# A change to a kernel

A Trainium2 kernel in Tile. Each change is traced through the code before it is run; then its result is given, and at the end why.

## The kernel

This version passes the check below.

~~~python
from contextlib import ExitStack
import concourse.bass as bass
import concourse.tile as tile
from concourse import mybir
from concourse.masks import make_identity
from concourse._compat import with_exitstack
F32 = mybir.dt.float32
I32 = mybir.dt.int32
AF = mybir.ActivationFunctionType
ALU = mybir.AluOpType
AX = mybir.AxisListType
PSUM = bass.MemoryType.PSUM
P = 128
S = 512
D = 256
H = 16
DH = 16
FF = 768
NT = S // P
NC = D // P
NF = FF // P
HALF = 32
NG = 4
WIN = P + 2 * HALF
W = NG + WIN
KC = W // 2
STARTS = [min(max(P * t - HALF, 0), S - WIN) for t in range(NT)]
SCALE = 0.25
DEQUANT = 1.0 / 127.0
EPS = 1e-5
MASKED = -1.0e30
C_PAR = 0
C_HEAD = C_PAR + 2
C_PERM = C_HEAD + 8
C_COS = C_PERM + P
C_SIN = C_COS + S
C_MASK = C_SIN + S
C_ALL = C_MASK + NT * W
G_MASK = 0
G_DIAG = G_MASK + NT * W
G_SEL = G_DIAG + D
G_ALL = G_SEL + NG
U = 64
NU = S // U
KP = HALF + S + HALF
SCORES = "scores"
SCORES_SLOT = 2.6
B_SLOTS = 89.0
A_WORK = 50.0
F_WORK = 31.0
SWAP = [i ^ 1 for i in range(32)]
@with_exitstack
def kernel_body(
    ctx: ExitStack,
    tc: tile.TileContext,
    x: bass.AP,
    wq: bass.AP,
    wk: bass.AP,
    wv: bass.AP,
    wo: bass.AP,
    bqk: bass.AP,
    bv: bass.AP,
    bo: bass.AP,
    wqkv: bass.AP,
    wout: bass.AP,
    bout: bass.AP,
    w_gate: bass.AP,
    w_up: bass.AP,
    w_down: bass.AP,
    c_all: bass.AP,
    c_glob: bass.AP,
    c_spread: bass.AP,
    out: bass.AP,
):
    nc = tc.nc
    B = x.shape[0]
    const = ctx.enter_context(tc.tile_pool(name="const", bufs=1))
    xpool = ctx.enter_context(tc.tile_pool(name="xpool", bufs=4))
    w1 = ctx.enter_context(tc.tile_pool(name="w1", bufs=1))
    w2 = ctx.enter_context(tc.tile_pool(name="w2", bufs=2))
    w3 = ctx.enter_context(tc.tile_pool(name="w3", bufs=3))
    ps_s = ctx.enter_context(tc.tile_pool(name="ps_s", bufs=1, space=PSUM))
    ps_y = ctx.enter_context(tc.tile_pool(name="ps_y", bufs=1, space=PSUM))
    ps_u = ctx.enter_context(tc.tile_pool(name="ps_u", bufs=3, space=PSUM))
    def load_x(b):
        t = xpool.tile([P, NT, D], F32, tag="x", name=f"x_{b}")
        nc.sync.dma_start(t, x[b].rearrange("(t p) d -> p t d", p=P))
        return t
    x_next = load_x(0)
    ident = const.tile([P, P], F32, tag="ident", name="ident")
    make_identity(nc, ident)
    masks = const.tile([P, C_PERM], F32, tag="masks", name="masks")
    nc.scalar.dma_start(masks, c_all[:, 0:C_PERM])
    perm = w1.tile([P, P], F32, tag="db", name="perm")
    nc.scalar.dma_start(perm, c_all[:, C_PERM : C_PERM + P])
    cos = const.tile([P, S], F32, tag="cos", name="cos")
    nc.scalar.dma_start(cos, c_all[:, C_COS : C_COS + S])
    sins = const.tile([P, S], F32, tag="sins", name="sins")
    nc.scalar.dma_start(sins, c_all[:, C_SIN : C_SIN + S])
    cglob = const.tile([H * NG, G_ALL - G_DIAG], F32, tag="cglob", name="cglob")
    nc.scalar.dma_start(cglob, c_glob[:, G_DIAG:G_ALL])
    par_mask = masks[:, C_PAR : C_PAR + 2]
    head_mask = masks[:, C_HEAD : C_HEAD + 8]
    g_diag = cglob[:, 0:D]
    g_sel = cglob[:, D : D + NG]
    def load_w(ap, name, n=NC):
        t = const.tile([P, n, ap.shape[1]], F32, tag=name, name=name)
        nc.sync.dma_start(t, ap.rearrange("(c p) e -> p c e", p=P))
        return t
    wq_sb = load_w(wq, "wq_sb")
    wk_sb = load_w(wk, "wk_sb")
    wv_sb = load_w(wv, "wv_sb")
    wo_sb = load_w(wo, "wo_sb")
    bqk_sb = const.tile([P, 2, NC], F32, tag="bqk_sb", name="bqk_sb")
    nc.scalar.dma_start(bqk_sb, bqk)
    bv_sb = const.tile([P, NC], F32, tag="bv_sb", name="bv_sb")
    nc.scalar.dma_start(bv_sb, bv.rearrange("(c p) -> p c", p=P))
    bias_sb = {}
    for name, ap in (("bo", bo), ("bout", bout)):
        t = const.tile([P, D], F32, tag=name, name=name)
        nc.scalar.dma_start(t, ap.partition_broadcast(P))
        bias_sb[name] = t
    sign = const.tile([P, 1], F32, tag="sign", name="sign")
    nc.vector.tensor_reduce(sign, perm, AX.X, ALU.add, negate=True)
    nc.vector.tensor_scalar(sins, sins, sign, None, ALU.mult)
    mask3 = const.tile([P, 3, P], F32, tag="mask3", name="mask3")
    nc.gpsimd.memset(mask3, 0.0)
    for i in range(2):
        rows = mask3[U * i : U * i + U]
        for low in (True, False):
            nc.gpsimd.affine_select(
                out=rows,
                in_=rows,
                pattern=[[0, 3], [1 if low else -1, P]],
                compare_op=ALU.is_ge,
                fill=MASKED,
                base=0 if low else 2 * HALF,
                channel_multiplier=-1 if low else 1,
            )
    nc.gpsimd.memset(mask3[0:U, 0, 0 : HALF + NG], MASKED)
    nc.gpsimd.memset(mask3[U:P, 2, P - HALF : P], MASKED)
    def dequant(ap, name, n, by):
        raw = w1.tile([P, n, ap.shape[1]], I32, tag="ht", name=f"raw_{name}")
        nc.sync.dma_start(raw, ap.rearrange("(c p) e -> p c e", p=P))
        t = const.tile([P, n, ap.shape[1]], F32, tag=name, name=name)
        nc.vector.tensor_scalar(t, raw, by, None, ALU.mult)
        return t
    wg_sb = dequant(w_gate, "wg_sb", NC, DEQUANT)
    wu_sb = dequant(w_up, "wu_sb", NC, DEQUANT)
    wd_sb = dequant(w_down, "wd_sb", NF, 0.5 * DEQUANT)
    wqkv_sb = load_w(wqkv, "wqkv_sb")
    wout_sb = load_w(wout, "wout_sb")
    neg_half = const.tile([P, NT], F32, tag="neg_half", name="neg_half")
    nc.gpsimd.memset(neg_half, -0.5)
    va = const.tile([P, NT, H // 2, 3, DH], F32, tag="va", name="va")
    vb = const.tile([P, NT, H // 2, 3, DH], F32, tag="vb", name="vb")
    vw = [const.tile([P, NT, H // 2, 3, DH], F32, tag=f"vw{i}", name=f"vw{i}") for i in range(2)]
    kp = const.tile([P, NC, KP], F32, tag="kp", name="kp")
    for t in (va, vb, *vw, kp):
        nc.gpsimd.memset(t, 0.0)
    ps = ps_u.tile([P, S], F32, tag="u", name="ps_bo")
    for kc in range(NC):
        nc.tensor.matmul(
            ps[:, :D],
            bv_sb[:, kc : kc + 1].to_broadcast([P, P]),
            wo_sb[:, kc, :],
            start=(kc == 0),
            stop=(kc == NC - 1),
        )
    nc.vector.tensor_tensor(bias_sb["bo"], bias_sb["bo"], ps[:, :D], ALU.add)
    def normalize(xt, tag):
        stats = w2.tile([P, NT, 6], F32, tag="stats", name=f"stats_{tag}")
        mv = w2.tile([P, NT, 2], F32, tag="mv", name=f"mv_{tag}")
        for t in range(NT):
            nc.vector.bn_stats(stats[:, t, :], xt[:, t, :])
            nc.vector.bn_aggr(mv[:, t, :], stats[:, t, :])
        rstd = w2.tile([P, NT], F32, tag="rstd", name=f"rstd_{tag}")
        nc.gpsimd.tensor_scalar(rstd, mv[:, :, 1], EPS, None, ALU.add)
        nc.gpsimd.tensor_tensor(rstd, rstd, neg_half, ALU.pow)
        xn = w1.tile([P, NT, D], F32, tag="xn", name=f"xn_{tag}")
        for t in range(NT):
            nc.vector.tensor_scalar(
                xn[:, t, :],
                xt[:, t, :],
                mv[:, t, 0:1],
                rstd[:, t : t + 1],
                ALU.subtract,
                ALU.mult,
            )
        return xn
    def turned(xn, tag):
        xnt = w2.tile([P, NC, S], F32, tag="xnt", name=f"xnt_{tag}")
        for c in range(NC):
            ps = ps_u.tile([P, S], F32, tag="u", name=f"lt_{tag}_{c}")
            for t in range(NT):
                nc.tensor.transpose(
                    ps[:, t * P : (t + 1) * P], xn[:, t, c * P : (c + 1) * P], ident
                )
            if c == 0:
                nc.vector.tensor_copy(xnt[:, c, :], ps)
            else:
                nc.scalar.copy(xnt[:, c, :], ps)
        return xnt
    def add_bias(xt, name):
        nc.gpsimd.tensor_tensor(
            xt, xt, bias_sb[name].unsqueeze(1).to_broadcast([P, NT, D]), ALU.add
        )
    def project_out(xt, t, y_of, w_sb, n, tag):
        po = ps_u.tile([P, S], F32, tag="u", name=f"po_{tag}_{t}")
        for c in range(n):
            nc.tensor.matmul(
                po[:, :D], y_of(c), w_sb[:, c, :], start=(c == 0), stop=(c == n - 1)
            )
        nc.vector.tensor_tensor(xt[:, t, :], xt[:, t, :], po[:, :D], ALU.add)
    def values(dst, xnt, w_sb, lo, tag):
        for t in range(NT):
            ps = ps_u.tile([P, S], F32, tag="u", name=f"psv_{tag}_{t}")
            for kc in range(NC):
                nc.tensor.matmul(
                    ps[:, :D],
                    xnt[:, kc, t * P : (t + 1) * P],
                    w_sb[:, kc, lo : lo + D],
                    start=(kc == 0),
                    stop=(kc == NC - 1),
                )
            src = ps[:, :D].rearrange("p (g two d) -> p g two d", two=2, d=DH)
            if t % 2:
                nc.vector.tensor_copy(dst[:, t, :, 0::2, :], src)
            else:
                nc.scalar.copy(dst[:, t, :, 0::2, :], src)
            yield 0.9
    def channels(xnt, w_sb, lo, tag):
        ps = ps_u.tile([P, S], F32, tag="u", name=f"psc_{tag}")
        for kc in range(NC):
            nc.tensor.matmul(
                ps, w_sb[:, kc, lo : lo + P], xnt[:, kc, :], start=(kc == 0), stop=(kc == NC - 1)
            )
        return ps
    def by_channel(rden, n, pool, tag, name):
        rdc = pool.tile([P, n, H, DH], F32, tag=tag, name=name)
        nc.gpsimd.tensor_copy(rdc, rden.unsqueeze(3).to_broadcast([P, n, H, DH]))
        return rdc.rearrange("p n h d -> p n (h d)")
    def split_heads(dst, src, oc):
        for par in range(2):
            nc.vector.tensor_scalar(
                dst[:, par, oc, :], src, par_mask[:, par : par + 1], None, ALU.mult
            )
    def window_attention(b, xt, xnt):
        add_bias(xt, "bo")
        q = [w3.tile([P, S], F32, tag="tmp", name=f"q_{b}_{oc}") for oc in range(NC)]
        qp = w1.tile([P, 2, NC, S], F32, tag="qa", name=f"qa_{b}")
        for oc in range(NC):
            ps = channels(xnt, wk_sb, oc * P, f"ka{b}_{oc}")
            nc.scalar.activation(
                kp[:, oc, HALF : HALF + S], ps, AF.Identity, bias=bqk_sb[:, 1, oc : oc + 1]
            )
            ps = channels(xnt, wq_sb, oc * P, f"qa{b}_{oc}")
            nc.scalar.activation(q[oc], ps, AF.Identity, bias=bqk_sb[:, 0, oc : oc + 1])
            split_heads(qp, q[oc], oc)
            yield 3.6
        yield from values(va, xnt, wv_sb, 0, f"a{b}")
        nc.sync.dma_start(vw[0][HALF:P], va[0 : P - HALF])
        nc.sync.dma_start(vw[0][0:HALF, 1:NT], va[P - HALF : P, 0 : NT - 1])
        nc.sync.dma_start(vw[1][0 : P - HALF], va[HALF:P])
        nc.sync.dma_start(vw[1][P - HALF : P, 0 : NT - 1], va[0:HALF, 1:NT])
        kg = w1.tile([P, NC, 8, NG], F32, tag="kg", name=f"kg_{b}")
        for oc in range(NC):
            nc.gpsimd.tensor_tensor(
                kg[:, oc],
                kp[:, oc, HALF : HALF + NG].unsqueeze(1).to_broadcast([P, 8, NG]),
                head_mask.unsqueeze(2).to_broadcast([P, 8, NG]),
                ALU.mult,
            )
        sgp = ps_u.tile([P, NT, H * NG], F32, tag="u", name=f"sgp_{b}")
        for t in range(NT):
            for oc in range(NC):
                nc.tensor.matmul(
                    sgp[:, t, oc * 32 : oc * 32 + 32],
                    q[oc][:, t * P : (t + 1) * P],
                    kg[:, oc],
                    start=True,
                    stop=True,
                )
        sg = w1.tile([P, NT, 4, NC, 2 * NG], F32, tag="sg", name=f"sg_{b}")
        for oc in range(NC):
            nc.vector.tensor_copy(
                sg[:, :, :, oc, :],
                sgp[:, :, oc * 32 : oc * 32 + 32].rearrange("p t (j m) -> p t j m", j=4),
            )
        xg = w1.tile([P, NC, H, NG], F32, tag="xg", name=f"xg_{b}")
        nc.gpsimd.tensor_copy(xg, xnt[:, :, 0:NG].unsqueeze(2).to_broadcast([P, NC, H, NG]))
        vg_ps = ps_u.tile([P, S], F32, tag="u", name=f"vgp_{b}")
        for kc in range(NC):
            nc.tensor.matmul(
                vg_ps[: H * NG, :D],
                xg[:, kc],
                wv_sb[:, kc, :],
                start=(kc == 0),
                stop=(kc == NC - 1),
            )
        vg = w1.tile([H * NG, D], F32, tag="vg", name=f"vg_{b}")
        nc.vector.tensor_tensor(vg, vg_ps[: H * NG, :D], g_diag, ALU.mult)
        glob = global_queries(b, q)
        next(glob)
        yield 3.0
        def scores(t):
            mask = mask3[:, 0 if t == 0 else 2 if t == NT - 1 else 1, :]
            sc = w2.tile([P, 4, NC, 2, P + NG], F32, tag="sc", name=f"sc_{b}_{t}")
            flat = sc.rearrange("p j c two w -> p (j c two) w")
            small = w2.tile([P, 2, H], F32, tag="small", name=f"sm_{b}_{t}")
            rden = w2.tile([P, 1, H], F32, tag="rden_a", name=f"rda_{b}_{t}")
            kept[t] = sc, rden
            nc.vector.tensor_copy(
                flat[:, :, P:], sg[:, t].rearrange("p j c (two n) -> p (j c two) n", two=2)
            )
            ps = ps_s.tile([P, 4, NC, 2, P], F32, tag="s", name=f"sa_{b}_{t}")
            for oc in range(NC):
                for par in range(2):
                    for half in range(2):
                        for j in range(4):
                            rows = slice(32 * j, 32 * j + 32)
                            u = 2 * t + half
                            nc.tensor.matmul(
                                ps[U * half : U * half + U, j, oc, par, :],
                                qp[rows, par, oc, u * U : (u + 1) * U],
                                kp[rows, oc, u * U : u * U + P],
                                start=True,
                                stop=True,
                            )
            nc.vector.tensor_tensor(
                flat[:, :, 0:P],
                ps.rearrange("p j c two w -> p (j c two) w"),
                mask.unsqueeze(1).to_broadcast([P, H, P]),
                ALU.add,
            )
            for hs in (slice(0, H // 2), slice(H // 2, H)):
                part = flat[:, hs, :]
                nc.vector.tensor_reduce(small[:, 0, hs], part, AX.X, ALU.max, negate=True)
                nc.gpsimd.tensor_tensor(
                    part,
                    part,
                    small[:, 0, hs].unsqueeze(2).to_broadcast([P, H // 2, P + NG]),
                    ALU.add,
                )
                nc.scalar.activation(part, part, AF.Exp, scale=SCALE)
                nc.vector.tensor_reduce(small[:, 1, hs], part, AX.X, ALU.add)
            nc.vector.reciprocal(
                rden[:, 0, :].rearrange("p (c j two) -> p j c two", c=NC, j=4),
                small[:, 1, :].rearrange("p (j c two) -> p j c two", c=NC, j=4),
            )
        def weighted(t, at_last=None):
            sc, rden = kept.pop(t)
            pg_ps = ps_u.tile([P, S], F32, tag="u", name=f"pgp_{b}_{t}")
            pq = w2.tile([P, H * NG], F32, tag="pq", name=f"pq_{b}_{t}")
            for oc in range(NC):
                nc.gpsimd.tensor_copy(
                    pq[:, oc * 32 : oc * 32 + 32].rearrange("p (j two n) -> p j two n", j=4, n=NG),
                    sc[:, :, oc, :, P:],
                )
            nc.tensor.transpose(pg_ps[: H * NG, :P], pq, ident)
            rdc = by_channel(rden, 1, w1, "rdc", f"rdca_{b}_{t}")
            for oc in range(NC):
                nc.tensor.transpose(
                    pg_ps[:, (1 + oc) * P : (2 + oc) * P],
                    rdc[:, 0, oc * P : (oc + 1) * P],
                    ident,
                )
            pg = w2.tile([P, 1 + NC, P], F32, tag="pg", name=f"pgs_{b}_{t}")
            nc.vector.tensor_copy(pg[: H * NG, 0, :], pg_ps[: H * NG, :P])
            nc.scalar.copy(pg[:, 1:, :], pg_ps[:, P : 3 * P])
            db = pg[:, 1:, :]
            parts = [(oc, par) for oc in range(NC) for par in range(2)]
            pts = []
            def turn(oc, par):
                ps = ps_u.tile([P, 4, P], F32, tag="u", name=f"tp_{b}_{t}_{oc}_{par}")
                for j in range(4):
                    nc.tensor.transpose(ps[:, j, :], sc[:, j, oc, par, 0:P], ident)
                pt = w3.tile([P, 4, P], F32, tag="pt", name=f"pt_{b}_{t}_{oc}_{par}")
                if par:
                    nc.vector.tensor_copy(pt, ps)
                else:
                    nc.scalar.copy(pt, ps)
                pts.append(pt)
            turn(*parts[0])
            yield 1.2
            y_ps = ps_u.tile([P, NC, P], F32, tag="u", name=f"ya_{b}_{t}")
            for n, (oc, par) in enumerate(parts):
                if n == 0:
                    for c in range(NC):
                        nc.tensor.matmul(
                            y_ps[:, c, :],
                            vg[:, c * P : (c + 1) * P],
                            pg[: H * NG, 0, :],
                            start=(c == 0),
                            stop=False,
                            skip_group_check=True,
                        )
                for half in range(2):
                    for j in range(4):
                        nc.tensor.matmul(
                            y_ps[32 * j : 32 * j + 32, oc, U * half : U * half + U],
                            vw[half][:, t, 4 * oc + j, par : par + 2, :],
                            pts[n][:, j, U * half : U * half + U],
                            start=False,
                            stop=True,
                            skip_group_check=True,
                        )
                if n + 1 < len(parts):
                    turn(*parts[n + 1])
                if n == 2 and at_last:
                    at_last()
                if n + 1 < len(parts):
                    yield 1.4
            yt = w2.tile([P, NC, P], F32, tag="yta", name=f"yt_{b}_{t}")
            nc.vector.tensor_tensor(yt, y_ps, db, ALU.mult)
            if t == 0:
                nc.scalar.copy(yt[:, :, 0:NG], kept["glob"])
            kept[t] = yt
        def finish(t):
            yt = kept.pop(t)
            project_out(xt, t, lambda c: yt[:, c, :], wo_sb, NC, f"a{b}")
            yield 0.9
        kept = {}
        yield SCORES
        scores(0)
        yield 0.0
        next(glob)
        yield 0.5
        next(glob)
        yield 2.0
        for t in range(NT):
            if t + 1 < NT:
                yield SCORES
                scores(t + 1)
                yield 0.0
            yield from weighted(t, (lambda: kept.update(glob=next(glob))) if t == 0 else None)
            yield 1.4
            if t:
                yield from finish(t - 1)
        yield from finish(NT - 1)
    def global_queries(b, q):
        R = H * NG
        qg = w1.tile([P, NC, 8, NG], F32, tag="qg", name=f"qg_{b}")
        ps = ps_u.tile([P, S], F32, tag="u", name=f"gq_{b}")
        for oc in range(NC):
            nc.gpsimd.tensor_tensor(
                qg[:, oc],
                q[oc][:, 0:NG].unsqueeze(1).to_broadcast([P, 8, NG]),
                head_mask.unsqueeze(2).to_broadcast([P, 8, NG]),
                ALU.mult,
            )
            nc.tensor.matmul(
                ps[32 * oc : 32 * oc + 32, :],
                qg[:, oc],
                kp[:, oc, HALF : HALF + S],
                start=True,
                stop=True,
            )
        gp = w3.tile([R, S], F32, tag="tmp", name=f"gp_{b}")
        small = w1.tile([R, 4], F32, tag="gsmall", name=f"gsm_{b}")
        nc.vector.tensor_reduce(small[:, 0:1], ps[:R, :], AX.X, ALU.max)
        nc.vector.tensor_scalar(small[:, 1:2], small[:, 0:1], -SCALE, None, ALU.mult)
        nc.scalar.activation(
            gp, ps[:R, :], AF.Exp, bias=small[:, 1:2], scale=SCALE, accum_out=small[:, 2:3]
        )
        nc.vector.reciprocal(small[:, 3:4], small[:, 2:3])
        yield
        tp = ps_u.tile([P, NT, R], F32, tag="u", name=f"tg_{b}")
        for c in range(NT):
            nc.tensor.transpose(tp[:, c, :], gp[:, c * P : (c + 1) * P], ident[:R, :R])
        pg = w1.tile([P, NT, R], F32, tag="pgq", name=f"pgq_{b}")
        nc.scalar.copy(pg, tp)
        yield
        og = ps_u.tile([P, S], F32, tag="u", name=f"og_{b}")
        for c in range(NT):
            nc.tensor.matmul(
                og[:R, :D],
                pg[:, c, :],
                va[:, c, :, 0::2, :],
                start=(c == 0),
                stop=(c == NT - 1),
            )
        om = w1.tile([R, D], F32, tag="om", name=f"om_{b}")
        nc.vector.scalar_tensor_tensor(
            om, og[:R, :D], small[:, 3:4], g_diag, ALU.mult, ALU.mult
        )
        yield
        yp = ps_u.tile([P, NC, NG], F32, tag="u", name=f"yg_{b}")
        for oc in range(NC):
            nc.tensor.matmul(
                yp[:, oc, :], om[:, oc * P : (oc + 1) * P], g_sel, start=True, stop=True
            )
        yg = w1.tile([P, NC, NG], F32, tag="yg", name=f"ygs_{b}")
        nc.vector.tensor_copy(yg, yp)
        yield yg
    def feed_forward(b, xt, xnt, tag, between=lambda f: None):
        ht = w1.tile([P, NF, S], F32, tag="ht", name=f"ht_{tag}{b}")
        for f in range(NF):
            gate = channels(xnt, wg_sb, f * P, f"g{tag}{b}_{f}")
            th = w3.tile([P, S], F32, tag="tmp", name=f"th_{tag}{b}_{f}")
            nc.scalar.activation(th, gate, AF.Tanh, scale=0.5)
            nc.vector.scalar_tensor_tensor(th, th, 1.0, gate, ALU.add, ALU.mult)
            yield 1.7
            up = channels(xnt, wu_sb, f * P, f"u{tag}{b}_{f}")
            nc.vector.tensor_tensor(ht[:, f, :], th, up, ALU.mult)
            between(f)
            yield 1.7
        for t in range(NT):
            project_out(
                xt, t, lambda c: ht[:, c, t * P : (t + 1) * P], wd_sb, NF, f"{tag}{b}"
            )
            yield 2.6
    def rotary_attention(b, xt, xnt):
        add_bias(xt, "bout")
        yield 2.0
        yield from values(vb, xnt, wqkv_sb, 2 * D, f"b{b}")
        def rotated(dst, src, t1):
            nc.vector.stream_shuffle(t1, src, SWAP)
            nc.gpsimd.tensor_tensor(dst, src, cos, ALU.mult)
            nc.vector.tensor_tensor(t1, t1, sins, ALU.mult)
            nc.vector.tensor_tensor(dst, dst, t1, ALU.add)
        qp = w1.tile([P, 2, NC, S], F32, tag="qb", name=f"qb_{b}")
        qr = w1.tile([P, 2, NC, S], F32, tag="qr", name=f"qr_{b}")
        kt = w1.tile([P, NC, S], F32, tag="kt", name=f"kt_{b}")
        kr = w1.tile([P, NC, S], F32, tag="kr", name=f"kr_{b}")
        for oc in range(NC):
            tmp = w2.tile([P, 4, S], F32, tag="ptb", name=f"tmpb_{b}_{oc}")
            qt, qrt = tmp[:, 0, :], tmp[:, 1, :]
            ps = channels(xnt, wqkv_sb, oc * P, f"qb{b}_{oc}")
            nc.scalar.copy(qt, ps)
            split_heads(qp, qt, oc)
            rotated(qrt, qt, tmp[:, 2, :])
            split_heads(qr, qrt, oc)
            yield 1.5
            ps = channels(xnt, wqkv_sb, D + oc * P, f"kb{b}_{oc}")
            nc.scalar.copy(kt[:, oc, :], ps)
            rotated(kr[:, oc, :], kt[:, oc, :], tmp[:, 3, :])
            yield 1.5
        den = w1.tile([P, NT, H], F32, tag="den", name=f"den_{b}")
        for oc in range(NC):
            for par in range(2):
                for t in range(NT):
                    ps = ps_s.tile([P, 4, S], F32, tag="s", name=f"dn_{b}_{oc}_{par}_{t}")
                    for j in range(4):
                        rows = slice(32 * j, 32 * j + 32)
                        nc.tensor.matmul(
                            ps[:, j, :],
                            qp[rows, par, oc, t * P : (t + 1) * P],
                            kt[rows, oc, :],
                            start=True,
                            stop=True,
                        )
                    for j in range(4):
                        h = 8 * oc + 2 * j + par
                        nc.scalar.activation(
                            ps[:, j, :],
                            ps[:, j, :],
                            AF.Exp,
                            scale=SCALE,
                            accum_out=den[:, t, h : h + 1],
                        )
                    yield 3.2
        rden = w1.tile([P, NT, H], F32, tag="rden", name=f"rden_{b}")
        nc.vector.reciprocal(rden, den)
        db = w1.tile([P, NC, S], F32, tag="db", name=f"db_{b}")
        rdc = by_channel(rden, NT, w2, "ptb", f"rdcb_{b}")
        def turn_den(oc):
            bp = ps_u.tile([P, S], F32, tag="u", name=f"dbp_{b}_{oc}")
            for t in range(NT):
                nc.tensor.transpose(
                    bp[:, t * P : (t + 1) * P], rdc[:, t, oc * P : (oc + 1) * P], ident
                )
            nc.scalar.copy(db[:, oc, :], bp)
        yt = db
        strips = [slice(32 * j, 32 * j + 32) for j in range(4)]
        y_of = {}
        def numerators(oc, segments):
            tag = f"{b}_{oc}_{segments[0][0]}_{segments[0][1]}"
            ps = ps_s.tile([P, 4, S], F32, tag="s", name=f"nm_{tag}")
            for c, par, at in segments:
                n = S - c * P
                for j, rows in enumerate(strips):
                    nc.tensor.matmul(
                        ps[:, j, at : at + n],
                        kr[rows, oc, c * P : (c + 1) * P],
                        qr[rows, par, oc, c * P :],
                        start=True,
                        stop=True,
                    )
            pt = w2.tile([P, 4, S], F32, tag="ptb", name=f"ptb_{tag}")
            nc.scalar.activation(pt, ps, AF.Exp, scale=SCALE)
            for _, _, at in segments:
                nc.gpsimd.affine_select(
                    out=pt[:, :, at : at + P],
                    in_=pt[:, :, at : at + P],
                    pattern=[[0, 4], [1, P]],
                    compare_op=ALU.is_ge,
                    fill=0.0,
                    base=0,
                    channel_multiplier=-1,
                )
            return pt
        def products(oc, segments, pt):
            if oc not in y_of:
                y_of[oc] = ps_y.tile([P, S], F32, tag="y", name=f"yb_{b}_{oc}"), set()
            y_ps, seen = y_of[oc]
            for c, par, at in segments:
                n = S - c * P
                seen.add((c, par))
                for j, rows in enumerate(strips):
                    nc.tensor.matmul(
                        y_ps[rows, c * P :],
                        vb[:, c, 4 * oc + j, par : par + 2, :],
                        pt[:, j, at : at + n],
                        start=len(seen) == 1,
                        stop=len(seen) == 2 * NT,
                    )
            if len(seen) == 2 * NT:
                nc.vector.tensor_tensor(yt[:, oc, :], y_ps, db[:, oc, :], ALU.mult)
        fits = [[(0, 0, 0)], [(0, 1, 0)]]
        fits += [[(1, par, 0), (3, par, S - P)] for par in range(2)]
        fits += [[(2, 0, 0), (2, 1, S // 2)]]
        groups = [(oc, segments) for oc in range(NC) for segments in fits]
        pts = []
        for i, g in enumerate(groups):
            if i == 1:
                turn_den(0)
                turn_den(1)
            pts.append(numerators(*g))
            if i:
                products(*groups[i - 1], pts[i - 1])
            yield 2.0
        products(*groups[-1], pts[-1])
        yield 1.5
        for t in range(NT):
            project_out(
                xt, t, lambda c: yt[:, c, t * P : (t + 1) * P], wout_sb, NC, f"b{b}"
            )
            yield 1.0
    def chain(*parts):
        for p in parts:
            yield from p
    def store(b):
        nc.sync.dma_start(out[b].rearrange("(t p) d -> p t d", p=P), xs[b])
        yield 0.0
    def alone(work):
        for _ in work:
            pass
    def side_by_side(lead, lead_len, *streams):
        total = lead_len + NT * SCORES_SLOT * (len(streams) > 1)
        streams = [[0.0, *s, None] for s in streams]
        at = 0.0
        while True:
            waiting = [s for s in streams if s[3] == SCORES and s[0] <= at / total]
            if waiting:
                s = waiting[0]
                s[3] = None
                next(s[1])
                at += SCORES_SLOT
            else:
                step = next(lead, None)
                if step is None:
                    break
                at += step
            for s in streams:
                while s[0] < at / total and s[3] != SCORES:
                    step = next(s[1], None)
                    if step is None:
                        s[0] = 9.0
                    elif step == SCORES:
                        s[3] = SCORES
                    else:
                        s[0] += step / s[2]
        for s in streams:
            alone(s[1])
    xs = {0: x_next, 1: load_x(1)}
    xn = {}
    xnt = {}
    def norm(stage, b):
        xn[stage] = normalize(xs[b], f"{stage}{b}")
    def turn(stage, b):
        xnt[stage] = turned(xn[stage], f"{stage}{b}")
    def local(b, wait=0.0, rest=0.0):
        yield wait
        norm("a", b)
        yield 4.0
        turn("a", b)
        yield from window_attention(b, xs[b], xnt["a"])
        norm("f", b)
        yield 4.0
        turn("f", b)
        yield rest
    def rotary(b):
        turn("b", b)
        yield from rotary_attention(b, xs[b], xnt["b"])
    def feeds(b):
        if b + 1 < B:
            yield from feed_forward(b + 1, xs[b + 1], xnt["f"], "f")
        if b:
            norm("h", b - 1)
            yield 3.0
            turn("h", b - 1)
            yield from feed_forward(b - 1, xs[b - 1], xnt["h"], "h")
            yield from store(b - 1)
    with tc.manual_schedule(engines={mybir.EngineType.PE}):
        alone(local(0))
        side_by_side(
            feed_forward(0, xs[0], xnt["f"], "f"), F_WORK, (local(1), A_WORK)
        )
        for b in range(B):
            norm("b", b)
            if b + 2 < B:
                xs[b + 2] = load_x(b + 2)
            streams = []
            if b + 2 < B:
                wait, rest = 0.14 * A_WORK, 0.04 * A_WORK
                streams.append((local(b + 2, wait, rest), A_WORK + wait + rest))
            streams.append((feeds(b), F_WORK * ((b + 1 < B) + (b > 0)) + 3.0 * (b > 0)))
            side_by_side(rotary(b), B_SLOTS, *streams)
        norm("h", B - 1)
        turn("h", B - 1)
        alone(chain(feed_forward(B - 1, xs[B - 1], xnt["h"], "h"), store(B - 1)))
def _constants():
    import numpy as np
    p = np.arange(P)
    c_all = np.zeros((P, C_ALL), np.float32)
    for par in range(2):
        c_all[:, C_PAR + par] = (p // DH) % 2 == par
    for h in range(P // DH):
        c_all[:, C_HEAD + h] = p // DH == h
    even = p[p % 2 == 0]
    c_all[even + 1, C_PERM + even] = -1.0
    c_all[even, C_PERM + even + 1] = 1.0
    i = ((p % DH) // 2).astype(np.float32)
    theta = np.power(np.float32(10000.0), np.float32(-2.0) * (i - np.float32(1.0)) / np.float32(DH))
    ang = np.arange(S, dtype=np.float32)[None, :] * theta.astype(np.float32)[:, None]
    c_all[:, C_COS : C_COS + S] = np.cos(ang)
    c_all[:, C_SIN : C_SIN + S] = np.sin(ang)
    c_glob = np.zeros((H * NG, G_ALL), np.float32)
    seen = 0
    for t in range(NT):
        key = STARTS[t] + np.arange(WIN)
        query = P * t + p
        window = np.abs(query[:, None] - key[None, :]) <= HALF
        first = np.broadcast_to(t > 0, (P, NG))
        ok = np.concatenate([first, window | (key < NG)[None, :]], axis=1)
        at = C_MASK + t * W
        c_all[:, at : at + W] = np.where(ok, 0.0, MASKED)
        new = np.concatenate([np.zeros(NG, bool), key >= seen])
        c_glob[:, G_MASK + t * W : G_MASK + (t + 1) * W] = np.where(new, 0.0, MASKED)
        seen = STARTS[t] + WIN
    r = np.arange(H * NG)
    c_glob[:, G_DIAG : G_DIAG + D] = (np.arange(D) // DH)[None, :] == (r // NG)[:, None]
    c_glob[:, G_SEL : G_SEL + NG] = np.arange(NG)[None, :] == (r % NG)[:, None]
    c_spread = (np.arange(D) // DH)[None, :] == np.arange(H)[:, None]
    return c_all, c_glob, c_spread.astype(np.float32)
def kernel(**inputs):
    import numpy as np
    import concourse.bacc as bacc
    from concourse.bass_utils import run_bass_kernel_spmd
    a = {k.removeprefix("L0_"): np.asarray(v) for k, v in inputs.items()}
    c_all, c_glob, c_spread = _constants()
    cols = lambda v: v.reshape(NC, P).T
    sent = {
        "x": a["attn_a_x"],
        "wq": a["attn_a_Wq"].T,
        "wk": a["attn_a_Wk"].T,
        "wv": a["attn_a_Wv"].T,
        "wo": a["attn_a_Wo"].T,
        "bqk": np.stack([cols(a["attn_a_bq"]), cols(a["attn_a_bk"])], axis=1),
        "bv": a["attn_a_bv"],
        "bo": a["attn_a_bo"],
        "wqkv": a["attn_b_Wqkv"],
        "wout": a["attn_b_Wout"],
        "bout": a["attn_b_bout"],
        "w_gate": a["ffn_w_gate"].T,
        "w_up": a["ffn_w_up"].T,
        "w_down": a["ffn_w_down"].T,
        "c_all": c_all,
        "c_glob": c_glob,
        "c_spread": c_spread,
    }
    nc = bacc.Bacc("TRN2", target_bir_lowering=False, num_devices=1)
    arrays, args = {}, []
    for name, v in sent.items():
        v = np.ascontiguousarray(v)
        arrays[f"in_{name}_dram"] = v
        args.append(
            nc.dram_tensor(
                f"in_{name}_dram", v.shape, mybir.dt.from_np(v.dtype), kind="ExternalInput"
            ).ap()
        )
    args.append(
        nc.dram_tensor("out_0_dram", sent["x"].shape, F32, kind="ExternalOutput").ap()
    )
    with tile.TileContext(nc) as tc:
        kernel_body(tc, *args)
    r = run_bass_kernel_spmd(nc, [arrays], core_ids=[0])
    return r.results[0]["out_0_dram"]
~~~

## The check

Each version is built for the chip and then run in the instruction-level simulator with its race detector on. The run must end, and the outputs must be finite and agree with the reference within bounds. A version can fail by a data race, a semaphore race, a deadlock, NaN or inf, wrong values, a read of memory that it has not written, or a refusal by the build. The simulator fills memory that was never written with NaN and refuses most reads of bytes that still belong to an earlier tile. Tile gives a tile its slot at its first write; tiles of one tag take their slots in the order in which the code first writes them, while other ready work may be reordered; a deadlock over slots is found when the kernel is built. The race detector takes semaphore waits and drains, with what follows from them, as order. Queue order serves between TensorE's matmuls and transposes, except in the row-tile case below; on another engine it does not order a compute instruction's write after an earlier compute instruction's read, whatever the distance. It also counts as data races, when nothing orders them, two engines on one PSUM bank and 32-partition quadrant, reads included; two matmuls from different row tiles of one tiling mode into one bank and quadrant; and two Pool instructions in which different Q7 cores both read or both write the same 16 partitions, the cores being counted from each operand's start partition. A wait on an engine's compute instruction covers its earlier compute instructions. Most reads of SBUF or PSUM bytes last written under another tensor's name are refused, padding included.

## Change 1, to the kernel above

~~~diff
--- before.py
+++ after.py
@@ -44,10 +44,10 @@
 NU = S // U
 KP = HALF + S + HALF
 SCORES = "scores"
-SCORES_SLOT = 2.6
-B_SLOTS = 89.0
-A_WORK = 50.0
-F_WORK = 31.0
+SCORES_SLOT = 2.8
+B_SLOTS = 94.0
+A_WORK = 48.0
+F_WORK = 32.4
 SWAP = [i ^ 1 for i in range(32)]
 @with_exitstack
 def kernel_body(
@@ -257,7 +257,7 @@
             ps = channels(xnt, wq_sb, oc * P, f"qa{b}_{oc}")
             nc.scalar.activation(q[oc], ps, AF.Identity, bias=bqk_sb[:, 0, oc : oc + 1])
             split_heads(qp, q[oc], oc)
-            yield 3.6
+            yield 3.5
         yield from values(va, xnt, wv_sb, 0, f"a{b}")
         nc.sync.dma_start(vw[0][HALF:P], va[0 : P - HALF])
         nc.sync.dma_start(vw[0][0:HALF, 1:NT], va[P - HALF : P, 0 : NT - 1])
@@ -302,7 +302,7 @@
         nc.vector.tensor_tensor(vg, vg_ps[: H * NG, :D], g_diag, ALU.mult)
         glob = global_queries(b, q)
         next(glob)
-        yield 3.0
+        yield 4.0
         def scores(t):
             mask = mask3[:, 0 if t == 0 else 2 if t == NT - 1 else 1, :]
             sc = w2.tile([P, 4, NC, 2, P + NG], F32, tag="sc", name=f"sc_{b}_{t}")
@@ -382,7 +382,7 @@
                     nc.scalar.copy(pt, ps)
                 pts.append(pt)
             turn(*parts[0])
-            yield 1.2
+            yield 0.9
             y_ps = ps_u.tile([P, NC, P], F32, tag="u", name=f"ya_{b}_{t}")
             for n, (oc, par) in enumerate(parts):
                 if n == 0:
@@ -410,7 +410,7 @@
                 if n == 2 and at_last:
                     at_last()
                 if n + 1 < len(parts):
-                    yield 1.4
+                    yield 1.6 if n == 0 else 1.3
             yt = w2.tile([P, NC, P], F32, tag="yta", name=f"yt_{b}_{t}")
             nc.vector.tensor_tensor(yt, y_ps, db, ALU.mult)
             if t == 0:
@@ -427,14 +427,14 @@
         next(glob)
         yield 0.5
         next(glob)
-        yield 2.0
+        yield 3.7
         for t in range(NT):
             if t + 1 < NT:
                 yield SCORES
                 scores(t + 1)
                 yield 0.0
             yield from weighted(t, (lambda: kept.update(glob=next(glob))) if t == 0 else None)
-            yield 1.4
+            yield 0.8
             if t:
                 yield from finish(t - 1)
         yield from finish(NT - 1)
@@ -500,11 +500,11 @@
             th = w3.tile([P, S], F32, tag="tmp", name=f"th_{tag}{b}_{f}")
             nc.scalar.activation(th, gate, AF.Tanh, scale=0.5)
             nc.vector.scalar_tensor_tensor(th, th, 1.0, gate, ALU.add, ALU.mult)
-            yield 1.7
+            yield 1.75
             up = channels(xnt, wu_sb, f * P, f"u{tag}{b}_{f}")
             nc.vector.tensor_tensor(ht[:, f, :], th, up, ALU.mult)
             between(f)
-            yield 1.7
+            yield 1.75
         for t in range(NT):
             project_out(
                 xt, t, lambda c: ht[:, c, t * P : (t + 1) * P], wd_sb, NF, f"{tag}{b}"
@@ -559,7 +559,7 @@
                             scale=SCALE,
                             accum_out=den[:, t, h : h + 1],
                         )
-                    yield 3.2
+                    yield 3.4
         rden = w1.tile([P, NT, H], F32, tag="rden", name=f"rden_{b}")
         nc.vector.reciprocal(rden, den)
         db = w1.tile([P, NC, S], F32, tag="db", name=f"db_{b}")
@@ -629,7 +629,7 @@
             pts.append(numerators(*g))
             if i:
                 products(*groups[i - 1], pts[i - 1])
-            yield 2.0
+            yield 2.2
         products(*groups[-1], pts[-1])
         yield 1.5
         for t in range(NT):
@@ -647,32 +647,38 @@
         for _ in work:
             pass
     def side_by_side(lead, lead_len, *streams):
+        work = sum(s[1] for s in streams)
+        streams = [[s[2], (s[3] - s[2]) / s[1], s[0], None] for s in streams]
         total = lead_len + NT * SCORES_SLOT * (len(streams) > 1)
-        streams = [[0.0, *s, None] for s in streams]
-        at = 0.0
+        per_slot = work / total
+        at, budget = 0.0, 0.0
         while True:
             waiting = [s for s in streams if s[3] == SCORES and s[0] <= at / total]
             if waiting:
-                s = waiting[0]
-                s[3] = None
-                next(s[1])
-                at += SCORES_SLOT
+                waiting[0][3] = None
+                next(waiting[0][2])
+                step = SCORES_SLOT
             else:
                 step = next(lead, None)
                 if step is None:
                     break
-                at += step
-            for s in streams:
-                while s[0] < at / total and s[3] != SCORES:
-                    step = next(s[1], None)
-                    if step is None:
-                        s[0] = 9.0
-                    elif step == SCORES:
-                        s[3] = SCORES
-                    else:
-                        s[0] += step / s[2]
+            at += step
+            budget += step * per_slot
+            while budget > 0.0:
+                able = [s for s in streams if s[3] is None and s[0] <= at / total + 0.1]
+                if not able:
+                    break
+                s = min(able, key=lambda s: s[0])
+                step = next(s[2], None)
+                if step is None:
+                    streams.remove(s)
+                elif step == SCORES:
+                    s[3] = SCORES
+                else:
+                    s[0] += step * s[1]
+                    budget -= step
         for s in streams:
-            alone(s[1])
+            alone(s[2])
     xs = {0: x_next, 1: load_x(1)}
     xn = {}
     xnt = {}
@@ -680,16 +686,14 @@
         xn[stage] = normalize(xs[b], f"{stage}{b}")
     def turn(stage, b):
         xnt[stage] = turned(xn[stage], f"{stage}{b}")
-    def local(b, wait=0.0, rest=0.0):
-        yield wait
+    def local(b):
         norm("a", b)
-        yield 4.0
+        yield 1.0
         turn("a", b)
         yield from window_attention(b, xs[b], xnt["a"])
         norm("f", b)
-        yield 4.0
+        yield 1.0
         turn("f", b)
-        yield rest
     def rotary(b):
         turn("b", b)
         yield from rotary_attention(b, xs[b], xnt["b"])
@@ -698,14 +702,14 @@
             yield from feed_forward(b + 1, xs[b + 1], xnt["f"], "f")
         if b:
             norm("h", b - 1)
-            yield 3.0
+            yield 1.0
             turn("h", b - 1)
             yield from feed_forward(b - 1, xs[b - 1], xnt["h"], "h")
             yield from store(b - 1)
     with tc.manual_schedule(engines={mybir.EngineType.PE}):
         alone(local(0))
         side_by_side(
-            feed_forward(0, xs[0], xnt["f"], "f"), F_WORK, (local(1), A_WORK)
+            feed_forward(0, xs[0], xnt["f"], "f"), F_WORK, (local(1), A_WORK, 0.0, 1.0)
         )
         for b in range(B):
             norm("b", b)
@@ -713,9 +717,8 @@
                 xs[b + 2] = load_x(b + 2)
             streams = []
             if b + 2 < B:
-                wait, rest = 0.14 * A_WORK, 0.04 * A_WORK
-                streams.append((local(b + 2, wait, rest), A_WORK + wait + rest))
-            streams.append((feeds(b), F_WORK * ((b + 1 < B) + (b > 0)) + 3.0 * (b > 0)))
+                streams.append((local(b + 2), A_WORK, 0.12, 0.95))
+            streams.append((feeds(b), F_WORK * ((b + 1 < B) + (b > 0)), 0.0, 1.0))
             side_by_side(rotary(b), B_SLOTS, *streams)
         norm("h", B - 1)
         turn("h", B - 1)
~~~

### Trace

1. Hunks in order.
- Constants: `SCORES_SLOT` 2.8, `B_SLOTS` 94.0, `A_WORK` 48.0, `F_WORK` 32.4. Only the order of generator steps moves.
- `window_attention` yields: 3.5, 4.0, 0.9, 1.6/1.3, 3.7, 0.8. They shift where other streams enter, so they touch tags `tmp`, `u`, `s`, `xnt`, `xn` by order only.
- `feed_forward` yields: 1.75. Tags `tmp`, `ht`, `u`.
- `rotary_attention` yields: 3.4 in denominators, 2.2 in numerators. Tags `s`, `ptb`, `u`, `y`.
- `side_by_side`: a stream becomes `[pos, rate, generator, flag]`. A budget replaces the position test, and a lookahead of 0.1 is added.
- `local`: the initial wait and the final rest are gone, and 4.0 becomes 1.0 between norm and turn. `feeds`: 3.0 becomes 1.0.
- Calls: `(local(b + 2), A_WORK, 0.12, 0.95)` and `(feeds(b), ..., 0.0, 1.0)`.

2. Scheduler fields. `s[1]` in the incoming tuple is the work and `s[2]`, `s[3]` are start and end. The new list holds start, `(end-start)/work`, generator, None. `next(waiting[0][2])`, `next(s[2], None)` and `alone(s[2])` all index the generator. `streams.remove(s)` happens while `able` is a separate list, and it compares s with s by identity first. When a SCORES flag is pending, `able` excludes it. The mechanism runs; `len(streams) > 1` is evaluated after the rebuild with the same count.

3. Does PE order equal code order? `tc.manual_schedule(engines={mybir.EngineType.PE})` wraps all streams, so TensorE instructions stay in the order of the `next` calls. Copies and elementwise work on other engines can move, TensorE work cannot. Any shared tag must therefore see the old readers of one of its slots on PE before a PE instruction that depends on the new tile.

4. The tightest such tag is `xnt`: `w2.tile([P, NC, S], F32, tag="xnt")`, bufs=2. Allocation order: a(0), f(0), a(1), f(1), then b(0), then a(2) when B >= 3.
For the first `side_by_side` (one stream, lead `feed_forward(0)`), f(0) and a(1) are live. f(1) comes only after all of window attention on batch 1, whose last PE readers of a(1) are the `vg_ps` chain's operand copy and the projections, all far earlier. f(1) gets a(1)'s slot. That call is clean.

5. Call b=0 with B >= 3. `norm("b", 0)` precedes it. The first lead step is `turn("b", 0)`, since no stream has a SCORES flag. b(0) takes the slot of f(0), whose readers are finished. Live now: f(1), for `feed_forward(1)`, and b(0), for `rotary_attention(0)`. Question: can `turn("a", 2)` come before one of them is finished on PE?

6. Numbers for b=0. Feeds work is 32.4 * (1 + 0) = 32.4, local 48, work 80.4. total = 94 + 4*2.8 = 105.2. per_slot = 0.7643. Rates: feeds 1/32.4 = 0.03086, local 0.83/48 = 0.01729.
- Lead yields 2.0: at 2.0, budget 1.529. Local 0.12 > 0.119, not able. Feeds step 1: budget -0.221, pos 0.054.
- values t=0: at 2.9, budget 0.466. Feeds step 2: -1.284, pos 0.108.
- t=1: at 3.8, budget -0.596.
- t=2: at 4.7, budget 0.092. Feeds 0.108 is below local 0.12. Feeds step 3: -1.658, pos 0.162.
- t=3: at 5.6, budget -0.970.
- oc=0 q: at 7.1, budget 0.176. Local 0.12 <= 0.0675+0.1 and is the minimum. It runs `norm("a", 2)`: budget -0.824, pos 0.1373.
- oc=0 k: at 8.6, budget 0.323. Local 0.1373 is below feeds 0.162, so local runs again.

7. What that second local step issues. After `yield 1.0` comes `turn("a", b)`, then `window_attention` up to its first `yield 3.5`. This is one uninterrupted `next`. On PE it puts the transposes lt_a2_0, lt_a2_1, then `channels(xnt, wk_sb, ...)`, whose matmul reads `xnt[:, kc, :]` of a(2). That matmul needs `nc.vector.tensor_copy(xnt[:, c, :], ps)`, the first write of a(2), which needs an `xnt` slot.

8. Who still holds the slots at at=8.6? Rotary has issued values and oc=0 q and k only. Its oc=1 calls, `channels(xnt, wqkv_sb, oc * P, ...)` and `channels(xnt, wqkv_sb, D + oc * P, ...)`, read b(0) and lie later on PE. Feeds has done three steps: gate 0, up 0, gate 1. Its up 1 and later `channels(xnt, wu_sb, ...)` read f(1), also later on PE. Both slots have readers behind the a(2) projection in the fixed PE order.

9. Is there an escape? The PSUM buffers of `u` let the transposes issue but not the projection matmul, which depends on the blocked copy. The other engines can reorder, but none of them can retire a matmul that has not been reached. The cycle is: projection of a(2) → copy into a(2) → slot release of b(0) or f(1) → later PE matmul → PE queue behind the projection.

10. Contrast with the old pacing: wait 7 of 59 puts local at 0.1186 of 99.4, so `norm("a")` came only once at > 11.8, after the oc=1 k projection at 11.6. The 0.1 lookahead with start 0.12 removes that guard.

11. A middle call, 0 < b < B-2: work 112.8, per_slot 1.072, feeds rate 0.01543. Feeds takes five steps by at 7.1 (pos 0.135), local norms at 8.6, feeds steps at 10.1, and local turns at 11.6, just after the oc=1 k projection. It just fits there. Only b=0, where feeds has half the work and its position climbs twice as fast, lets local overtake.

12. The `xn` tag (bufs=1) could fail by norm, norm, turn, turn in crossed order. In b=0 `norm("h")` is absent and `turn("b")` precedes `norm("a", 2)`, so it closes there. For later calls it need not be settled, since b=0 comes first.

13. Values, masks and shapes are untouched, so wrong values or an unwritten read have no source in these hunks. The value of B is not printed; the cycle needs B >= 3, which the `b + 2 < B` pipeline suggests. The forecast is a slot deadlock over `xnt` in the b=0 call, found at build.

Verdict before the run: it deadlocks (chance of passing: 5 in 100).

### Result

The version deadlocked.

~~~text
DeadlockException: Deadlock detected!
Tile x_4_4181 (needed by I-4182, InstDMACopy from kernel.py::87) is waiting for a slot of tag 'x' of pool 'xpool' (bufs=4); all of that tag's slots are held by x_0_79, x_1_163, x_2_1622, x_3_2839.
Tile xnt_a2_1714 (needed by I-1726, InstTensorCopy from kernel.py::202) is waiting for a slot of tag 'xnt' of pool 'w2' (bufs=2); all of that tag's slots are held by xnt_b0_1624, xnt_f1_1567.
If the tiles on a line above must be live at the same time, raise bufs= for their tag or give some of them another tag.
  line 799, in kernel: with tile.TileContext(nc) as tc:
~~~

## Trying a fix

Steps 6 to 9 found it: `xnt_a2_1714` waits at I-1726 while `xnt_b0_1624` and `xnt_f1_1567` hold both slots. The `x_4_4181` line follows from the stall. The start 0.12 must rise until `turn("a", 2)` follows the last rotary projection.

~~~diff
--- before.py
+++ after.py
@@ -718,5 +718,5 @@
             streams = []
             if b + 2 < B:
-                streams.append((local(b + 2), A_WORK, 0.12, 0.95))
+                streams.append((local(b + 2), A_WORK, 0.2, 0.95))
             streams.append((feeds(b), F_WORK * ((b + 1 < B) + (b > 0)), 0.0, 1.0))
             side_by_side(rotary(b), B_SLOTS, *streams)
~~~

With start 0.2 and lookahead 0.1, local needs `at` of 10.52 out of 105.2; the first lead boundary past that is 11.6, after the oc=1 k projection, in every such call. Then a(2) can take b(0)'s slot. The risk is crossed use of the single `xn` slot: norm and turn of h sit at 0.485 and 0.5, those of local near 0.2 and 0.94, so they should stay apart. Chance of passing: 90 in 100.

The patched version passed the check.

The run confirms that a start of 0.2 removes the slot deadlock and that no other failure shows in the check; the patched version was not run on a chip. It cures the fault for the check. It gives up the early start of `local`, also in the middle calls, where step 11 reckoned that `turn("a", b + 2)` fits at 0.12; no run tested that. A larger start for b=0 alone is another place, not run.

## Why change 1 failed

TensorE work keeps the order of the `next` calls under `manual_schedule`, and `xnt` has two slots in `w2`. A tile's first write must not wait for a release by TensorE work queued behind its own readers. The rule rests on the code and the message. Before the change, the position test without lookahead and the wait of 7/59 of 99.4 held `norm("a", 2)` back past 11.8.

On a chip. The build stops while the instructions are being ordered, so no program exists and nothing reaches a chip.

The trace in hindsight. Steps 6 to 9 decided it, and their numbers recount: budgets 0.466, 0.092, 0.176 and 0.323, and local at 0.1373 against feeds at 0.162. Steps 10 and 11 also recount (11.8 against 11.6; the middle call turns at 11.6).

Step 4 is false in "last PE readers of a(1) are the `vg_ps` chain's operand copy": that copy into `xg` is `nc.gpsimd.tensor_copy`; the PE readers are the projections. The conclusion is unaffected.

Step 13 left B open, and `x_4` settles it: `load_x(b + 2)` reaches 4 only if B is at least 5. Step 12 left the `xn` order in later calls open. For the patched version the build found no deadlock there; for the failing version it was not run.

To carry over. When a change alters how generator streams are interleaved under a fixed TensorE order, replay the scheduler's numbers for each kind of call, the first included, and check that the first TensorE reader of each new tile of a shared tag comes after the last TensorE reader of one of the tiles holding that tag's slots. A lookahead on position can cancel a start offset that was the only guard.
